# Router logits computed from transposed residual sums with mean-centred weights, scaled afterwards; MLP-to-routing pipeline reordered across PE, ACT and DVE

A Trainium2 kernel in raw Bass, reviewed for correctness before it was run.

## The reference

~~~python
import numpy as np
import jax
import jax.numpy as jnp
def _softmax(x, axis=-1):
    return jax.nn.softmax(x, axis=axis)
def _gelu(x):
    return jax.nn.gelu(x, approximate=True)
def _silu(x):
    return jax.nn.silu(x)
def _sigmoid(x):
    return jax.nn.sigmoid(x)
def _layernorm(x, axis=-1, eps=1e-05):
    m = jnp.mean(x, axis=axis, keepdims=True)
    v = jnp.var(x, axis=axis, keepdims=True)
    return (x - m) / jnp.sqrt(v + eps)
def _scatter_add(tgt, idx, src, axis=0):
    return tgt.at[idx].add(src)
def _segment_sum(src, seg, n):
    return jax.ops.segment_sum(src, seg, n)
kernel_name = 'mk_gnn_ffn_d1_gnn_r32_bd2e38'
def setup_inputs(seed: int=0):
    np.random.seed(seed)
    _w = jnp.asarray
    def _rec_inputs():
        import jax
        import jax.numpy as jnp
        _gk = jax.random.key(seed)
        x = -0.0002117 + 1 * jax.random.normal(jax.random.fold_in(_gk, 1), (3125, 256), jnp.float32)
        _s = jax.random.randint(jax.random.fold_in(_gk, 2), (25000,), 0, 3125, jnp.int32)
        _d = jax.random.randint(jax.random.fold_in(_gk, 3), (25000,), 0, 3125, jnp.int32)
        _loop = jnp.arange(3125, dtype=jnp.int32)
        src = jnp.concatenate([_s, _d, _loop])
        dst = jnp.concatenate([_d, _s, _loop])
        _o = jnp.argsort(dst, stable=True)
        src = src[_o]
        dst = dst[_o]
        return (x, src, dst)
    x, src, dst = _rec_inputs()
    def _L0_gnn_setup():
        import jax, jax.numpy as jnp
        import numpy as np
        N_NODES = 3125
        N_EDGES = 100000
        D = 256
        key = jax.random.key(seed)
        ks = jax.random.split(key, 6)
        x = jax.random.normal(ks[0], (N_NODES, D), dtype=jnp.float32)
        edge_src = jax.random.randint(ks[1], (N_EDGES,), 0, N_NODES, dtype=jnp.int32)
        edge_dst = jax.random.randint(ks[2], (N_EDGES,), 0, N_NODES, dtype=jnp.int32)
        w = jnp.ones((1,), dtype=jnp.float32) * 3.0
        W1 = jax.random.normal(ks[3], (64, D), dtype=jnp.float32) * 0.05
        W2 = jax.random.normal(ks[4], (32, 64), dtype=jnp.float32) * 0.1
        W3 = jax.random.normal(ks[5], (D, 32), dtype=jnp.float32) * 0.1
        return {'x': x, 'edge_src': edge_src, 'edge_dst': edge_dst, 'w': w, 'W1': W1, 'W2': W2, 'W3': W3}
    _L0_gnn_all = _L0_gnn_setup()
    _L0_gnn_in = {k: v for k, v in _L0_gnn_all.items() if k in ('w', 'W1', 'W2', 'W3')}
    del _L0_gnn_all
    def _L0_ffn_setup():
        import jax, jax.numpy as jnp
        import numpy as np
        E = 8
        K = 2
        D = 256
        H = 512
        DOUT = 256
        EPS = 1e-05
        key = jax.random.key(seed)
        ks = jax.random.split(key, 9)
        s = 0.02
        return {'x': jax.random.normal(ks[0], (4, 256, D), jnp.float32), 'gamma': 1.0 + 0.05 * jax.random.normal(ks[1], (D,), jnp.float32), 'beta': 0.05 * jax.random.normal(ks[2], (D,), jnp.float32), 'Wr': 0.01 * jax.random.normal(ks[3], (D, E), jnp.float32), 'br': jnp.zeros((E,), jnp.float32), 'W1': s * jax.random.normal(ks[4], (E, D, H), jnp.float32), 'b1': s * jax.random.normal(ks[5], (E, H), jnp.float32), 'W2': s * jax.random.normal(ks[6], (E, H, DOUT), jnp.float32), 'b2': s * jax.random.normal(ks[7], (E, DOUT), jnp.float32)}
    _L0_ffn_all = _L0_ffn_setup()
    _L0_ffn_in = {k: v for k, v in _L0_ffn_all.items() if k in ('gamma', 'beta', 'Wr', 'br', 'W1', 'b1', 'W2', 'b2')}
    del _L0_ffn_all
    return {'x': x, 'src': src, 'dst': dst, 'L0_gnn_w': _L0_gnn_in['w'], 'L0_gnn_W1': _L0_gnn_in['W1'], 'L0_gnn_W2': _L0_gnn_in['W2'], 'L0_gnn_W3': _L0_gnn_in['W3'], 'L0_ffn_gamma': _L0_ffn_in['gamma'], 'L0_ffn_beta': _L0_ffn_in['beta'], 'L0_ffn_Wr': _L0_ffn_in['Wr'], 'L0_ffn_br': _L0_ffn_in['br'], 'L0_ffn_W1': _L0_ffn_in['W1'], 'L0_ffn_b1': _L0_ffn_in['b1'], 'L0_ffn_W2': _L0_ffn_in['W2'], 'L0_ffn_b2': _L0_ffn_in['b2']}
def reference(x, src, dst, L0_gnn_w, L0_gnn_W1, L0_gnn_W2, L0_gnn_W3, L0_ffn_gamma, L0_ffn_beta, L0_ffn_Wr, L0_ffn_br, L0_ffn_W1, L0_ffn_b1, L0_ffn_W2, L0_ffn_b2):
    import jax
    import jax.numpy as jnp
    def _L0_gnn_ref(x, edge_src, edge_dst, w, W1, W2, W3):
        import jax, jax.numpy as jnp
        import numpy as np
        N_NODES = 3125
        N_EDGES = 100000
        D = 256
        agg = jax.ops.segment_sum(x[edge_dst], edge_src, num_segments=N_NODES)
        y = agg + w * x
        h = jax.nn.relu(jnp.einsum('nd,hd->nh', y, W1))
        h = jax.nn.relu(jnp.einsum('nh,gh->ng', h, W2))
        h = jax.nn.relu(jnp.einsum('ng,og->no', h, W3))
        return h + x
    def _L0_ffn_ref(x, gamma, beta, Wr, br, W1, b1, W2, b2):
        import jax, jax.numpy as jnp
        import numpy as np
        E = 8
        K = 2
        D = 256
        H = 512
        DOUT = 256
        EPS = 1e-05
        mu = jnp.mean(x, axis=-1, keepdims=True)
        var = jnp.mean(jnp.square(x - mu), axis=-1, keepdims=True)
        xn = (x - mu) * jax.lax.rsqrt(var + EPS) * gamma + beta
        logits = jnp.einsum('bsd,de->bse', xn, Wr) + br
        top_vals, top_idx = jax.lax.top_k(logits, K)
        w = jax.nn.softmax(top_vals, axis=-1)
        w_full = jnp.einsum('bsk,bske->bse', w, jax.nn.one_hot(top_idx, E, dtype=w.dtype))
        y = jnp.zeros(x.shape[:-1] + (DOUT,), x.dtype)
        for e in range(E):
            h = jax.nn.gelu(jnp.einsum('bsd,dh->bsh', xn, W1[e]) + b1[e], approximate=False)
            y_e = jnp.einsum('bsh,hd->bsd', h, W2[e]) + b2[e]
            y = y + y_e * w_full[..., e, None]
        return y
    x = x + _L0_gnn_ref(_layernorm(x, axis=-1), src, dst, L0_gnn_w, L0_gnn_W1, L0_gnn_W2, L0_gnn_W3)
    x = x + _L0_ffn_ref(_layernorm(x, axis=-1)[None], L0_ffn_gamma, L0_ffn_beta, L0_ffn_Wr, L0_ffn_br, L0_ffn_W1, L0_ffn_b1, L0_ffn_W2, L0_ffn_b2)[0]
    return x
_drawn_inputs = setup_inputs
def setup_inputs(seed=0):
    import zlib
    import numpy as np
    out = dict(_drawn_inputs(seed))
    spreads = {'L0_ffn_br': (0.0, 0.312)}
    factors = {'L0_ffn_gamma': 8.0,
     'L0_ffn_beta': 8.0,
     'L0_ffn_Wr': 3.117,
     'L0_ffn_b1': 22.076,
     'L0_ffn_b2': 8.0}
    for name, (base, spread) in spreads.items():
        noise = np.random.default_rng([zlib.crc32(name.encode()), seed]).standard_normal(out[name].shape)
        drawn = base * np.exp(spread * noise) if base else spread * noise
        out[name] = jnp.asarray(drawn.astype(out[name].dtype))
    for name, factor in factors.items():
        out[name] = (out[name] * factor).astype(out[name].dtype)
    return out
~~~

## The kernel before

This version passed the check below.

Parts that the change does not touch are left out, as marked.

~~~python
from contextlib import ExitStack
import concourse.bass as bass
from concourse import mybir
from concourse.alu_op_type import AluOpType as ALU
F32 = mybir.dt.float32
BF16 = mybir.dt.bfloat16
F16 = mybir.dt.float16
I32 = mybir.dt.int32
ACT = mybir.ActivationFunctionType
AX = mybir.AxisListType
P = 128
N = 3125
E = 53125
D = 256
T = 125
NT = N // T
G = 5
NG = NT // G
F1, F2 = 64, 32
EC = E // T
WD = 5
NQ = T // WD
NW = NT * NQ
CH = P
WC = WD * NT
WC2 = WC + 1
WB = 8
NBUF = 3
NC = -(-NQ // WB)
MAX_ROUNDS = -(-E // CH)
NX = 8
H = 512
KD, KH = D // P, H // P
NB = (2 * N + NX * (P - 1)) // P
MIN_QUADS = -(-(-(-2 * N // P)) // 4)
MAX_QUADS = NB // 4
EPS = 1e-5
MAGIC = 12582912.0
HALF_RANGE = 2048
NO_EDGE = -2.0e5
BIG = 3.0e38
def build(nc, x, src, dst, gnn_w, gW1, gW2, gW3, gamma, beta, Wr, br, W1, b1, W2, b2, out):
    ctx = ExitStack()
    with ctx:
        def sb(name, shape, dt, where=ctx):
            return where.enter_context(nc.sbuf_tensor(name, shape, dt))
        def sem(name):
            return ctx.enter_context(nc.semaphore(name))
        def ds(start, size):
            return bass.DynSlice(start, size)
        kl_dram = nc.dram_tensor("edge_key_lo", [E + CH, 2], F32, kind="Internal").ap()
        tok_dram = nc.dram_tensor("token_rows", [N, D], F32, kind="Internal").ap()
        pair_dram = nc.dram_tensor("pair_rows", [2 * N + NB * P, D], F32, kind="Internal").ap()
# ... lines 54 to 73 left out
        wr_gam = sb("wr_gam", [P, KD, NX], F32)
        br_sb = sb("br_sb", [T, NX], F32)
        br_bet = sb("br_bet", [T, NX], F32)
        gamT = sb("gamT", [P, KD], F32)
        betT = sb("betT", [P, KD], F32)
        w_sb = sb("w_sb", [P, 1], F32)
        tile1 = sb("tile1", [T, NT], F32)
        ex_m8 = sb("ex_m8", [T, NT, NX], F32)
        logit = sb("logit", [T, NT, NX], F32)
        wgt = sb("wgt", [T, NT, 2], F32)
        top = sb("top", [T, 12, NT], F32)
# ... lines 85 to 92 left out
        psum = ctx.enter_context(nc.psum_tensor("psum", [P, 8, 512], F32))
        acc = psum[:, 0:4, :].rearrange("p b c -> p (b c)")
        L = {n: sem("load_" + n) for n in ("dst", "src", "nextrow", "first", "small", "few", "experts")}
# ... lines 96 to 103 left out
        idx_ready, got_key = sem("idx_ready"), sem("got_key")
        rounds_ready = sem("rounds_ready")
        gW1_centred, var_ready, std_ready, rstd_ready, std_tried = sem("gW1_centred"), sem("var_ready"), sem("std_ready"), sem("rstd_ready"), sem("std_tried")
        xT_psum, xT_sb, z_psum, z_sb = sem("xT_psum"), sem("xT_sb"), sem("z_psum"), sem("z_sb")
        res_sum, zhi, zrest, zmid, zsplit = sem("res_sum"), sem("zhi"), sem("zrest"), sem("zmid"), sem("zsplit")
        keyT_psum, keyT_sb = sem("keyT_psum"), sem("keyT_sb")
        onehots, win_psum, win_sb = sem("onehots"), sem("win_psum"), sem("win_sb")
        at_in, applied, cts_pad = [[sem(f"at_in{i}_{k}") for k in range(2)] for i in range(NBUF)], sem("applied"), sem("cts_pad")
        y_ready, yT_psum, yT_sb = sem("y_ready"), sem("yT_psum"), sem("yT_sb")
        h2_psum, h2_sb, h3_psum = sem("h2_psum"), sem("h2_sb"), sem("h3_psum")
        tok_var, tok_std, tok_scale, tok_norm = sem("tok_var"), sem("tok_std"), sem("tok_scale"), sem("tok_norm")
        h3_used = sem("h3_used")
        tok_stored, tokT_psum, tokT_sb = sem("tok_stored"), sem("tokT_psum"), sem("tokT_sb")
        wr_ready, bias_psum, logit_psum = sem("wr_ready"), sem("bias_psum"), sem("logit_psum")
        bias_sb, logit_sb = sem("bias_sb"), sem("logit_sb")
        r_dve, r_pe, r_act = sem("r_dve"), sem("r_pe"), sem("r_act")
        pair_oh, pair_mm = sem("pair_oh"), sem("pair_mm")
        slots_ready, passed_ready, gcol_ready, scol_ready = sem("slots_ready"), sem("passed_ready"), sem("gcol_ready"), sem("scol_ready")
        xg_in = [sem(f"xg_in{i}") for i in range(4)]
        xgT_psum, xgT_sb, up_psum, up_sb = sem("xgT_psum"), sem("xgT_sb"), sem("up_psum"), sem("up_sb")
        w1_copied, gelu_sb = sem("w1_copied"), sem("gelu_sb")
        down_psum, down_sb = sem("down_psum"), sem("down_sb")
        scattered = [sem(f"scattered{i}") for i in range(4)]
        low_in = [sem(f"low_in{g}") for g in range(NG)]
        fin_in = [sem(f"fin_in{g}") for g in range(NG)]
# ... lines 129 to 179 left out
        b2_sb = sb("b2_sb", [P, NX, D], F32, lt)
        tok = sb("tok", [T, NT, D], F32, lt)
        xg = sb("xg", [P, 4, D], F32, lt)
        yb = sb("yb", [P, 4, D], F32, lt)
        tot = sb("tot", [P, NX, NT], F32, lt)
        blk = sb("blk", [P, 4, NX], F32, lt)
        gidx = sb("gidx", [P, NB], I32, lt)
        sidx = sb("sidx", [P, NB], I32, lt)
        ebi = sb("ebi", [1, NB], I32, lt)
        quads_i = sb("quads_i", [1, 1], I32, lt)
        mlp = ExitStack()
        y1 = sb("y1", [T, NT, F1], F32, mlp)
        y1T = sb("y1T", [F1, G, T], F32, mlp)
        stats2 = sb("stats2", [T, NT, 6], F32, mlp)
        mv2 = sb("mv2", [T, NT, 2], F32, mlp)
        std_2 = sb("std_2", [T, NT], F32, mlp)
        rstd2 = sb("rstd2", [T, NT], F32, mlp)
        shift2 = sb("shift2", [T, NT], F32, mlp)
        tokT = sb("tokT", [P, KD, G, T], F32, mlp)
        mlp.close()
        route = ExitStack()
        rt = [sb(f"rt{i}", [T, NT, NX], F32, route) for i in range(4)]
        mask = sb("mask", [T, 2, NT, NX], F32, route)
        sel = sb("sel", [T, NT, NX], BF16, route)
        pos = sb("pos", [T, 2, NT], F32, route)
        pblk = sb("pblk", [T, 2, NT], F32, route)
        pblk16 = sb("pblk16", [T, 2, NT, 2], BF16, route)
        plane16 = sb("plane16", [T, 2, NT, 2], BF16, route)
        tile16 = sb("tile16", [T, NT, 2], BF16, route)
        pairno16 = sb("pairno16", [T, 2, NT, 2], BF16, route)
        oh_lane = sb("oh_lane", [T, 2, NT, P], BF16, route)
# ... lines 211 to 236 left out
        def spread(eng, to, from_, s):
            for p0, p1 in ((0, 112), (112, T)):
                eng.dma_start(to[p0:p1], from_[p0:p1]).then_inc(s, 16)
        def load_x(eng, g):
            spread(eng, res[:, g * G:(g + 1) * G, :], x_t[:, g * G:(g + 1) * G, :], x_in[g])
        PAIRS = ((0, 2), (2, 4), (4, 5))
        Z_BANK = (7, 0, 1, 2, 4)
        IDLE_BANK = (7, 1, 2, 4, 0)
        FILLED = [len(range(i, NT, NBUF)) for i in range(NBUF)]
        SHARES = ((0, 6), (6, 12), (12, 18), (18, NT))
        H3 = (6, 7, 0)
        TURN = (1, 2)
        ALL_BUT_LAST = NT - G
        halves = ((0, 3), (3, 5))
        SET = 5
        LOW_TILES = (0, 4, 8, 12, 16)
        def at_count(r, i, par, half=1):
            return at_in[par][half], (r * FILLED[par] + i + 1) * 16
        PARTS = ((0, 12), (12, NT))
        def bank_of(c):
            return 4 + 2 * (c % 2)
        def fin(g):
            n = G * D
            flat = w1_sb[0:T].rearrange("p e k h -> p (e k h)")
            return flat[:, g * n:(g + 1) * n].rearrange("p (t d) -> p t d", t=G)
# ... lines 262 to 285 left out
        def _(sp):
# ... lines 287 to 297 left out
            sp.dma_start(wr_sb[:], Wr.rearrange("(a p) e -> p a e", p=P)).then_inc(L["few"], 16)
            sp.dma_start(w_sb[:], gnn_w.rearrange("(a b) -> a b", a=1).broadcast_to([P, 1])).then_inc(L["few"], 16)
            for to, from_ in ((gamT, gamma), (betT, beta)):
                sp.dma_start(to[:], from_.rearrange("(k p) -> p k", p=P), allow_slow_non_contiguous=True).then_inc(L["few"], 16)
            sp.dma_start(br_sb[:], br.rearrange("(a d) -> a d", a=1).broadcast_to([T, NX])).then_inc(L["few"], 16)
            sp.wait_ge(cts_pad, 1)
            sp.wait_ge(rounds_ready, 1)
            n_rounds = sp.value_load(rounds_i[0:1, 0:1], min_val=1, max_val=MAX_ROUNDS)
            with sp.Fori(0, n_rounds) as r:
                def turn(kt, i, par, first=False):
                    sp.wait_ge(win_sb, r * NT * NC + (kt + 1) * NC)
                    sp.nop(nofuse=True)
                    sp.wait_ge(applied, SET + r * NT + (0 if first else kt - 2))
                    sp.nop(nofuse=True)
                    for half, (h0, h1) in enumerate(PARTS):
# ... lines 313 to 322 left out
            sp.dma_start(w2_sb[:].rearrange("p e k h -> p (e k) h"),
                         W2.rearrange("e (k p) h -> p (e k) h", p=P)).then_inc(L["experts"], 16)
            sp.dma_start(b2_sb[:], b2.rearrange("(a e) h -> a e h", a=1).broadcast_to([P, NX, D])).then_inc(L["experts"], 16)
            for g in range(NG):
                sp.wait_ge(tok_norm, (g + 1) * G)
                spread(sp, tok_t[:, g * G:(g + 1) * G, :], tok[:, g * G:(g + 1) * G, :], tok_stored)
            sp.wait_ge(tok_stored, 32 * NG)
            sp.wait_ge(passed_ready, 1)
            def rows_written(k, g):
# ... lines 332 to 342 left out
        def _(pool):
# ... lines 344 to 353 left out
            pool.memset(hi_bias[:, 2:3], -MAGIC).then_inc(c_pool, 1)
            pool.memset(ones[:], 1.0).then_inc(c_pool, 1)
            pool.memset(eps[:], EPS).then_inc(c_pool, 1)
            pool.memset(eps2[:], EPS * EPS).then_inc(c_pool, 1)
# ... lines 358 to 414 left out
            pool.wait_ge(slots_ready, 1)
            pool.wait_ge(tok_stored, 32 * NG)
            for j in range(4):
                gather_column(j, j)
# ... lines 419 to 428 left out
        def _(act):
# ... lines 430 to 440 left out
            def copy_gW1T():
                act.wait_ge(gW1_psum, 1)
                act.copy(gW1T[:].rearrange("p k f -> p (k f)"), psum[:, 7, 0:2 * F1]).then_inc(c_act, 1)
            def copy_weights():
                act.wait_ge(c_pe, 1)
                act.copy(gW2T[:], psum[0:F1, 7, 2 * F1:2 * F1 + F2]).then_inc(c_act, 1)
                act.wait_ge(c_more, 2)
                act.copy(gW3T[0:F2, :], psum[0:F2, 7, 160:160 + D]).then_inc(c_act, 1)
                act.copy(b1T[:].rearrange("p e c -> p (e c)"), psum[:, 7, 416:416 + NX * KH]).then_inc(c_act, 1)
            def copy_xT(g):
                if g >= 2:
                    act.wait_ge(z_psum, g - 1)
                for i, (t0, t1) in enumerate(PAIRS):
                    n, k = (t1 - t0) * KD * T, g * len(PAIRS) + i
                    act.wait_ge(xT_psum, k + 1)
                    act.copy(xT[:, g % 2, i, 0:n], psum[:, 5 + k % 2, 0:n]).then_inc(xT_sb, 1)
            def deviation(g):
                act.wait_ge(var_ready, g + 1)
                act.activation(std[:, g * G:(g + 1) * G], mv[:, g * G:(g + 1) * G, 1], ACT.Sqrt,
                               bias=eps[0:T, :]).then_inc(std_ready, 1)
            def scale_z(g):
# ... lines 462 to 467 left out
                act.wait_ge(z_sb, (g + 1) * G)
                act.copy(z3[:, grp, 0, :], z[:, grp, :]).then_inc(zhi, 1)
            def copy_mid(g):
                act.wait_ge(zrest, g + 1)
                act.copy(z3[:, g * G:(g + 1) * G, 1, :], zres[:, g * G:(g + 1) * G, :]).then_inc(zmid, 1)
            for g in range(NG + 2):
                if g < NG:
# ... lines 475 to 486 left out
            with act.Fori(0, n_rounds) as r:
                for i, (w0, w1) in enumerate(((0, 4 * T), (4 * T, NW))):
                    act.wait_ge(keyT_psum, r * 4 + 2 + i + 1)
                    act.copy(keyT[:, 1, w0:w1, :], psum[:, 6 + i, 0:w1 - w0].unsqueeze(2).broadcast_to(
                        [P, w1 - w0, 2])).then_inc(keyT_sb, 1)
                def window(kt, par, c):
                    nw = min(WB, NQ - c * WB)
                    nb, wb = (2, WB // 2) if nw == WB else (1, nw)
                    bank = bank_of(c)
                    act.wait_ge(win_psum, 1 + r * NT * NC + kt * NC + c + 1)
                    d0 = c * WB * WD
                    act.copy(cts[:, par, :, d0:d0 + nw * WD].rearrange("p h (b d) -> p b h d", b=nb),
                             psum[:, bank:bank + nb, 0:wb * WC].rearrange("p b (d h) -> p b h d", h=NT)).then_inc(win_sb, 1)
                def tile(kt, i, par):
# ... lines 501 to 511 left out
            def relu_y(g):
                for h, (t0, t1) in enumerate(halves):
                    act.wait_ge(yT_psum, g * 2 + h + 1)
                    act.activation(y1T[:, t0:t1, :].rearrange("p t n -> p (t n)"), psum[0:F1, 4 + h, 0:(t1 - t0) * T],
                                   ACT.Relu).then_inc(yT_sb, 1)
            def relu_h2(g):
                for h, (t0, t1) in enumerate(halves):
                    act.wait_ge(h2_psum, g * 2 + h + 1)
                    act.activation(h2T[0:F2, t0:t1, :].rearrange("p t n -> p (t n)"), psum[0:F2, 4 + h, 0:(t1 - t0) * T],
                                   ACT.Relu).then_inc(h2_sb, 1)
            def deviation2(g):
                act.wait_ge(tok_var, g + 1)
                act.activation(std_2[:, g * G:(g + 1) * G], mv2[:, g * G:(g + 1) * G, 1], ACT.Sqrt,
                               bias=eps2[0:T, :], scale=1.0 + EPS).then_inc(tok_std, 1)
            def normalise2(g):
                act.wait_ge(tok_scale, g + 1)
                for t in range(g * G, (g + 1) * G):
                    act.activation(tok[:, t, :], res[:, t, :], ACT.Identity, bias=shift2[:, t:t + 1],
                                   scale=rstd2[:, t:t + 1]).then_inc(tok_norm, 1)
            def copy_tokT(g):
                for t in range(G):
                    act.wait_ge(tokT_psum, g * G + t + 1)
                    act.copy(tokT[:, :, t, :], psum[:, TURN[(g * G + t) % len(TURN)], 0:KD * T].rearrange(
                        "p (k n) -> p k n", k=KD)).then_inc(tokT_sb, 1)
            act.wait_ge(L["few"], 80)
            for k in range(KD):
                last = act.activation(wr_gam[:, k, :], wr_sb[:, k, :], ACT.Copy, scale=gamT[:, k:k + 1])
            last.then_inc(wr_ready, 1)
            relu_y(0)
            relu_h2(0)
            for k in range(NG + 1):
                if k + 1 < NG:
                    relu_y(k + 1)
                if k >= 1:
                    deviation2(k - 1)
                    normalise2(k - 1)
                if k + 1 < NG:
                    relu_h2(k + 1)
                if k >= 1:
                    if k >= 2:
                        act.wait_ge(logit_psum, k - 1)
                    copy_tokT(k - 1)
            act.wait_ge(r_dve, 1)
            act.activation(top[:, 3, :], top[:, 3, :], ACT.Exp).then_inc(r_act, 1)
            act.wait_ge(L["experts"], 48)
            act.wait_ge(slots_ready, 1)
            def copy_w1(b, j):
                e = act.value_load(ebi[0:1, ds(b, 1)], min_val=0, max_val=NX - 1)
                if not (static(b) and b < 2):
                    act.wait_ge(up_psum, b - 1)
                act.copy(w1_now[:, j % 2, :, :].rearrange("p k h -> p (k h)"),
                         w1_sb[:, ds(e, 1), :, :].rearrange("p a k h -> p (a k h)")).then_inc(w1_copied, 1)
            copy_w1(0, 0)
            def block(b, j, i, last):
                if not (last and j == 3):
                    copy_w1(b + 1, j + 1)
                act.wait_ge(up_sb, b + 1)
                if not (static(b) and b < 2):
                    act.wait_ge(down_psum, b - 1)
                act.activation(hT[:, j % 2, :, :].rearrange("p k n -> p (k n)"),
                               up[:, j % 2, :, :].rearrange("p k n -> p (k n)"), ACT.Gelu).then_inc(gelu_sb, 1)
            all_blocks(act, middle_quads(act), block)
            for g in range(NG):
                act.wait_ge(fin_done, g + 1)
                spread(act, out_t[:, g * G:(g + 1) * G, :], res[:, g * G:(g + 1) * G, :], out_stored)
            act.wait_ge(out_stored, 32 * NG)
        @block.tensor
        def _(pe):
            def keep_going(n, bank, c0):
                for _ in range(n):
                    pe.matmul(psum[:, bank, c0:c0 + 3 * P], later[:], later[:].unsqueeze(1).broadcast_to([P, 3, P]),
                              start=(bank != 3), stop=True, skip_group_check=(bank == 3))
            def turn_first_weights():
                pe.wait_ge(gW1_centred, 1)
                for k in range(KD):
                    last = pe.transpose(psum[:, 7, k * F1:(k + 1) * F1], gW1_sb[:, k * P:(k + 1) * P], ident[0:F1, 0:F1])
                last.then_inc(gW1_psum, 1)
            def turn_weights():
                pe.wait_ge(L["small"], 48)
                pe.wait_ge(z_sb, G)
                pe.transpose(psum[0:F1, 7, 2 * F1:2 * F1 + F2], gW2_sb[:], ident[0:F2, 0:F2])
                for k in range(KD):
                    pe.transpose(psum[0:F2, 7, 160 + k * P:160 + (k + 1) * P], gW3_sb[:, k, :], ident[:])
# ... lines 595 to 607 left out
            def first_layer(g):
                for i, (t0, t1) in enumerate(PAIRS):
                    pe.wait_ge(xT_sb, g * len(PAIRS) + i + 1)
                    if g >= 1:
                        keep_going(2, IDLE_BANK[g], 0)
# ... lines 613 to 618 left out
            def crossing_rows():
                pe.wait_ge(crossing, 2)
                for g in range(NG):
                    grp = slice(g * T, (g + 1) * T)
                    pe.matmul(psum[0:T, g, 0:EC + 1], crossed[:, grp], dst16[:], start=True, stop=True)
                    pe.matmul(psum[0:T, g, EC + 1:EC + 2], passed[:, grp], one16[:], start=True, stop=True).then_inc(rows_psum, 1)
            pe.wait_ge(c_dve, 2)
            keep_going(14, 7, 0)
# ... lines 627 to 634 left out
            pe.wait_ge(unsorted_dve, 1)
            pe.matmul(psum[:, 3, 0:1], ones[0:T, :], inv[:, 2:3], start=True, stop=True).then_inc(unsorted_pe, 1)
            first_layer(1)
            pe.wait_ge(start_dve, 1)
# ... lines 639 to 643 left out
            pe.wait_ge(size_dve, 1)
            pe.matmul(psum[0:1, 3, 0:NG], largest_size[:], ident[0:NG, 0:NG], start=True, stop=True).then_inc(size_pe, 1)
            turn_x_rows(3)
            first_layer(3)
# ... lines 648 to 660 left out
            with pe.Fori(0, n_rounds) as r:
# ... lines 662 to 699 left out
                def tile(kt, i, par):
                    for c in range(NC):
                        window(kt, par, c, False)
                        apply(kt - 2, i if par == 2 else i - 1, (par + 1) % NBUF, c)
                later_tiles(pe, tile)
                for kt in (NT - 2, NT - 1):
# ... lines 706 to 710 left out
            pe.wait_ge(L["few"], 80)
            def keep_at_it(n):
                for _ in range(n):
                    pe.matmul(psum[:, 3, 3 * P:4 * P], later[:], later[:], start=False, stop=True, skip_group_check=True)
            def turn_y(g):
                pe.wait_ge(y_ready, g + 1)
                if g >= 1:
                    pe.wait_ge(h2_sb, 2 * g)
                for h, (t0, t1) in enumerate(halves):
                    for t in range(t0, t1):
                        last = pe.transpose(psum[0:F1, 4 + h, (t - t0) * T:(t - t0 + 1) * T], y1[:, g * G + t, :], ident[0:T, 0:T])
                    last.then_inc(yT_psum, 1)
            def second_layer(g):
                for h, (t0, t1) in enumerate(halves):
                    pe.wait_ge(yT_sb, g * 2 + h + 1)
                    pe.matmul(psum[0:F2, 4 + h, 0:(t1 - t0) * T], gW2T[:], y1T[:, t0:t1, :].rearrange("p t n -> p (t n)"),
                              start=True, stop=True).then_inc(h2_psum, 1)
            def third_layer(g):
                for i in range(len(H3)):
                    if g >= 1:
                        pe.wait_ge(h3_used, (g - 1) * len(H3) + i + 1)
                    for t in range(2 * i, min(2 * i + 2, G)):
                        pe.wait_ge(h2_sb, g * 2 + (1 if t < 3 else 2))
                        c = (t % 2) * D
                        last = pe.matmul(psum[0:T, H3[i], c:c + D], h2T[:, t, :], gW3T[:], start=True, stop=True)
                    last.then_inc(h3_psum, 1)
            def turn_tokens(g):
                for t in range(G):
                    i = g * G + t
                    pe.wait_ge(tok_norm, i + 1)
                    if i >= len(TURN):
                        pe.wait_ge(tokT_sb, i + 1 - len(TURN))
                    for k in range(KD):
                        last = pe.transpose(psum[:, TURN[i % len(TURN)], k * T:(k + 1) * T], tok[:, i, k * P:(k + 1) * P], ident[0:T, 0:T])
                    last.then_inc(tokT_psum, 1)
                    if g == 0 and t == 0:
                        pe.wait_ge(bias_sb, 1)
                    if g < NG - 1:
                        keep_at_it(3)
            def logits(g):
                if g == 0:
                    pe.wait_ge(bias_sb, 1)
                if g == NG - 1:
                    pe.wait_ge(logit_sb, 1)
                for t in range(G):
                    pe.wait_ge(tokT_sb, g * G + t + 1)
                    c = P + (g * G + t) * NX
                    for k in range(KD):
                        last = pe.matmul(psum[0:T, 3, c:c + NX], tokT[:, k, t, :], wr_gam[:, k, :], start=(k == 0), stop=(k == KD - 1))
                    if t < G - 1:
                        keep_at_it(2)
                last.then_inc(logit_psum, 1)
            turn_y(0)
            second_layer(0)
            for k in range(NG + 2):
                if k + 1 < NG:
                    turn_y(k + 1)
                if 0 <= k - 2:
                    logits(k - 2)
                if k == 0:
                    pe.wait_ge(y_ready, NG)
                    pe.wait_ge(wr_ready, 1)
                    for i in range(KD):
                        last = pe.matmul(psum[0:T, 3, P - NX:P], betT[:, i:i + 1].broadcast_to([P, T]), wr_sb[:, i, :],
                                         start=(i == 0), stop=(i == KD - 1))
                    last.then_inc(bias_psum, 1)
                if k < NG:
                    third_layer(k)
                if k + 1 < NG:
                    second_layer(k + 1)
                if 0 <= k - 1 < NG:
                    turn_tokens(k - 1)
            pe.wait_ge(r_dve, 2)
            selv = sel[:].rearrange("p t e -> p (t e)")
            pe.matmul(psum[0:T, 4, 0:NT * NX], later[0:T, 0:T], selv, start=True, stop=True)
            pe.matmul(psum[:, 5, 0:NT * NX], ones16[0:T, :], selv, start=True, stop=True).then_inc(r_pe, 1)
            pe.matmul(psum[:, 6, 0:2 * NB], ones16[0:1, :], zeros16[:, 0:2 * NB], start=True, stop=True)
            for k in range(2):
                pe.wait_ge(pair_oh, k + 1)
                for t in range(NT):
                    last = pe.matmul(psum[:, 6, 0:2 * NB].rearrange("p (v b) -> p v b", v=2), oh_lane[:, k, t, :],
                                     oh_val[:, k, :, t, :], start=False, stop=True, skip_group_check=True)
                last.then_inc(pair_mm, 1)
            pe.wait_ge(L["experts"], 48)
            pe.wait_ge(slots_ready, 1)
            def turn_x(b, j, i):
                pe.wait_ge(xg_in[j], 16 * (i + 1))
                if not (static(b) and b < 2):
                    pe.wait_ge(xgT_sb, b - 1)
                for k in range(KD):
                    last = pe.transpose(psum[:, 6 + j % 2, k * P:(k + 1) * P], xg[:, j, k * P:(k + 1) * P], ident[:])
                last.then_inc(xgT_psum, 1)
            def up_mm(b, j):
                pe.wait_ge(w1_copied, b + 1)
                pe.wait_ge(xgT_sb, b + 1)
                if not (static(b) and b < 2):
                    pe.wait_ge(up_sb, b - 1)
                for c in range(KH):
# ... lines 809 to 813 left out
            def down_mm(b, j):
                e = pe.value_load(ebi[0:1, ds(b, 1)], min_val=0, max_val=NX - 1)
                pe.wait_ge(gelu_sb, b + 1)
                if not (static(b) and b < 2):
                    pe.wait_ge(down_sb, b - 1)
                for k in range(KH):
# ... lines 820 to 833 left out
        def _(dve):
# ... lines 835 to 842 left out
            dve.wait_ge(c_pool, 2)
            dve.tensor_scalar(ident[:], iota[:], part[:], None, ALU.is_equal).then_inc(c_dve, 1)
            dve.tensor_scalar(later[:], iota[:], part[:], None, ALU.is_gt).then_inc(c_dve, 1)
            done(dve.memset(one16[:], 1.0))
# ... lines 847 to 920 left out
            def rest_of_hi(g):
                grp = slice(g * G, (g + 1) * G)
                dve.wait_ge(zhi, g + 1)
                dve.tensor_tensor(zres[:, grp, :], z[:, grp, :], z3[:, grp, 0, :], ALU.subtract).then_inc(zrest, 1)
            def rest_of_mid(g):
                grp = slice(g * G, (g + 1) * G)
                dve.wait_ge(zmid, g + 1)
                dve.tensor_tensor(z3[:, grp, 2, :], zres[:, grp, :], z3[:, grp, 1, :], ALU.subtract).then_inc(zsplit, 1)
            rest_of_hi(0)
            moments(3)
# ... lines 931 to 958 left out
            with dve.Fori(0, n_rounds) as r:
                start(r)
                dve.wait_ge(got_key, (r + 1) * 16 * NG)
                for i, (w0, w1) in enumerate(((0, 4 * T), (4 * T, NW))):
                    dve.wait_ge(keyT_psum, r * 4 + i + 1)
                    shape = [P, w1 - w0, 2]
                    dve.tensor_tensor(keyT[:, 0, w0:w1, :], psum[:, 4 + i, 0:w1 - w0].unsqueeze(2).broadcast_to(shape),
                                      key_thr[:, w0:w1].unsqueeze(2).broadcast_to(shape), ALU.subtract).then_inc(keyT_sb, 1)
                done(dve.tensor_scalar(start_f[:, 0:NG], start_f[:, 0:NG], float(CH), float(E), ALU.add, ALU.min))
                settle()
# ... lines 969 to 995 left out
            for t in range(NT):
                dve.tensor_scalar(res[:, t, :], res[:, t, :], scale[:, 0, t:t + 1], scale[:, 1, t:t + 1],
                                  ALU.mult, ALU.add).then_inc(res_sum, 1)
            dve.wait_ge(res_sum, NT)
            dve.wait_ge(applied, SET + n_rounds * NT)
            def y_group(g):
                dve.scalar_tensor_tensor(y1[:, g * G:(g + 1) * G, :].rearrange("p t f -> p (t f)"),
                                         z[:, g * G:(g + 1) * G, :].rearrange("p t f -> p (t f)"), w_sb[0:T, :],
                                         acc[0:T, g * G * F1:(g + 1) * G * F1], ALU.mult, ALU.add).then_inc(y_ready, 1)
            def residual_group(g):
                for i in range(len(H3)):
                    dve.wait_ge(h3_psum, g * len(H3) + i + 1)
                    for t in range(2 * i, min(2 * i + 2, G)):
                        c = (t % 2) * D
                        last = dve.scalar_tensor_tensor(res[:, g * G + t, :], psum[0:T, H3[i], c:c + D], 0.0,
                                                        res[:, g * G + t, :], ALU.max, ALU.add)
                    last.then_inc(h3_used, 1)
                dve.wait_ge(h3_used, (g + 1) * len(H3))
            def moments2(g):
                for t in range(g * G, (g + 1) * G):
                    done(dve.bn_stats(stats2[:, t, :], res[:, t, :]))
                settle()
                for t in range(g * G, (g + 1) * G):
                    last = dve.bn_aggr(mv2[:, t, :], stats2[:, t, :])
                last.then_inc(tok_var, 1)
            def scales2(g):
                grp = slice(g * G, (g + 1) * G)
                dve.wait_ge(tok_std, g + 1)
                done(dve.reciprocal(rstd2[:, grp], std_2[:, grp]))
                settle()
                dve.scalar_tensor_tensor(shift2[:, grp], mv2[:, grp, 0], -1.0, rstd2[:, grp], ALU.mult, ALU.mult).then_inc(tok_scale, 1)
            for g in range(NG):
                y_group(g)
            dve.wait_ge(bias_psum, 1)
            dve.tensor_tensor(br_bet[:], psum[0:T, 3, P - NX:P], br_sb[:], ALU.add).then_inc(bias_sb, 1)
            dve.wait_ge(bias_sb, 1)
            for k in range(NG + 1):
                if k >= 1:
                    scales2(k - 1)
                if k < NG:
                    residual_group(k)
                    moments2(k)
            def top_two(t0, t1):
                ts, n = slice(t0, t1), t1 - t0
                shape = [T, n, NX]
                def over_experts(v):
                    return v.unsqueeze(2).broadcast_to(shape)
                def largest(v, m, a):
                    done(dve.tensor_reduce(m, v, AX.X, ALU.max))
                    settle()
                    done(dve.tensor_tensor(rt[0][:, ts, :], v, over_experts(m), ALU.is_equal))
                    settle()
                    done(dve.tensor_tensor(rt[1][:, ts, :], rt[0][:, ts, :], ex_m8[:, ts, :], ALU.mult))
                    settle()
                    done(dve.tensor_reduce(a, rt[1][:, ts, :], AX.X, ALU.min))
                    settle()
                def chosen(k, a):
                    done(dve.tensor_tensor(mask[:, k, ts, :], ex_m8[:, ts, :], over_experts(a), ALU.is_equal))
                dve.tensor_tensor(logit[:, ts, :], psum[0:T, 3, P + t0 * NX:P + t1 * NX].rearrange("p (t e) -> p t e", e=NX),
                                  br_bet[:].unsqueeze(1).broadcast_to(shape), ALU.add).then_inc(logit_sb, 1)
                dve.wait_ge(logit_sb, 1 if t0 == 0 else 2)
                largest(logit[:, ts, :], top[:, 0, ts], top[:, 1, ts])
                chosen(0, top[:, 1, ts])
                settle()
                done(dve.scalar_tensor_tensor(rt[2][:, ts, :], mask[:, 0, ts, :], -BIG, logit[:, ts, :], ALU.mult, ALU.add))
                settle()
                largest(rt[2][:, ts, :], top[:, 2, ts], top[:, 4, ts])
                done(dve.tensor_tensor(top[:, 5, ts], top[:, 1, ts], top[:, 4, ts], ALU.min))
                done(dve.tensor_tensor(top[:, 6, ts], top[:, 1, ts], top[:, 4, ts], ALU.max))
                settle()
                chosen(0, top[:, 5, ts])
                chosen(1, top[:, 6, ts])
                settle()
            dve.wait_ge(logit_psum, NG - 1)
            top_two(0, ALL_BUT_LAST)
            dve.wait_ge(logit_psum, NG)
            top_two(ALL_BUT_LAST, NT)
            dve.tensor_tensor(top[:, 3, :], top[:, 2, :], top[:, 0, :], ALU.subtract).then_inc(r_dve, 1)
            dve.tensor_tensor(sel[:], mask[:, 0, :, :], mask[:, 1, :, :], ALU.add).then_inc(r_dve, 1)
            dve.wait_ge(r_pe, 1)
            total = psum[:, 5, 0:NT * NX].rearrange("p (t e) -> p t e", e=NX)
            for e in range(NX):
                done(dve.tensor_tensor_scan(tot[:, e, :], ones[:, 0:NT], total[:, :, e], 0.0, ALU.mult, ALU.add))
            settle()
            floor_of(blk[:, 0, :], tot[:, :, NT - 1], P - 0.5, 1.0 / P)
            done(dve.tensor_tensor_scan(blk[:, 1, :], ones[:, 0:NX], blk[:, 0, :], 0.0, ALU.mult, ALU.add))
            settle()
            done(dve.tensor_tensor(blk[:, 2, :], blk[:, 1, :], blk[:, 0, :], ALU.subtract))
            settle()
# ... lines 1085 to 1089 left out
            settle()
            done(dve.tensor_tensor(rt[3][:], rt[2][:], blk[0:T, 3, :].unsqueeze(1).broadcast_to([T, NT, NX]), ALU.add))
            settle()
            for k in range(2):
# ... lines 1094 to 1099 left out
            def twice(v):
                return v.unsqueeze(len(v.shape)).broadcast_to(list(v.shape) + [2])
            done(dve.tensor_copy(pblk16[:], twice(pblk[:])))
            done(dve.tensor_copy(tile16[:], twice(tile1[:])))
            for k in range(2):
                done(dve.tensor_scalar(pairno16[:, k, :, :], ones[0:T, 0:2 * NT].rearrange("p (t w) -> p t w", w=2),
                                       pair_no[:, k:k + 1], None, ALU.mult))
            done(dve.scalar_tensor_tensor(plane16[:], twice(pblk[:]), -float(P), twice(pos[:]), ALU.mult, ALU.add))
            settle()
            for k in range(2):
                def over(v, n):
                    return v.unsqueeze(2).broadcast_to([T, NT, n // 2, 2])
                def counts(n):
                    return count_up[0:T, 0:n].rearrange("p (n w) -> p n w", w=2).unsqueeze(1).broadcast_to([T, NT, n // 2, 2])
# ... lines 1114 to 1170 left out
            dve.wait_ge(L["experts"], 48)
            def add_low_rows(t0, t1):
                dve.wait_ge(low_in[t0 // G], 32)
                for t in range(t0, t1):
                    if t > t0 and t % G == 0:
# ... lines 1176 to 1222 left out
_INS = ['x', 'src', 'dst', 'L0_gnn_w', 'L0_gnn_W1', 'L0_gnn_W2', 'L0_gnn_W3', 'L0_ffn_gamma', 'L0_ffn_beta',
        'L0_ffn_Wr', 'L0_ffn_br', 'L0_ffn_W1', 'L0_ffn_b1', 'L0_ffn_W2', 'L0_ffn_b2']
_OUTS = [((N, D), 'float32')]
def kernel(**inputs):
# ... lines 1227 to 1232 left out
    for name in _INS:
        a = _np.ascontiguousarray(inputs[name])
        arrays[f"in_{name}_dram"] = a
        args.append(nc.dram_tensor(f"in_{name}_dram", a.shape, _mybir.dt.from_np(a.dtype), kind="ExternalInput").ap())
    for i, (shape, dtype) in enumerate(_OUTS):
        dt = _mybir.dt.from_np(_np.dtype(dtype))
        args.append(nc.dram_tensor(f"out_{i}_dram", shape, dt, kind="ExternalOutput").ap())
# ... lines 1240 to 1243 left out
~~~

## The change

The router no longer waits for normalised tokens. PE transposes the raw residual rows as soon as DVE has produced them and multiplies them by router weights whose mean over D has been removed. DVE then scales each logit by the token's reciprocal deviation and adds the folded bias. This takes the deviation and normalise steps off the path to the logits, shortens the PE pipeline by one stage, and lets the first two groups' top-two selection run early.

~~~diff
--- before.py
+++ after.py
@@ -112,9 +112,9 @@
         y_ready, yT_psum, yT_sb = sem("y_ready"), sem("yT_psum"), sem("yT_sb")
         h2_psum, h2_sb, h3_psum = sem("h2_psum"), sem("h2_sb"), sem("h3_psum")
         tok_var, tok_std, tok_scale, tok_norm = sem("tok_var"), sem("tok_std"), sem("tok_scale"), sem("tok_norm")
         h3_used = sem("h3_used")
-        tok_stored, tokT_psum, tokT_sb = sem("tok_stored"), sem("tokT_psum"), sem("tokT_sb")
+        tok_stored, resT_psum, resT_sb = sem("tok_stored"), sem("resT_psum"), sem("resT_sb")
         wr_ready, bias_psum, logit_psum = sem("wr_ready"), sem("bias_psum"), sem("logit_psum")
         bias_sb, logit_sb = sem("bias_sb"), sem("logit_sb")
         r_dve, r_pe, r_act = sem("r_dve"), sem("r_pe"), sem("r_act")
         pair_oh, pair_mm = sem("pair_oh"), sem("pair_mm")
@@ -194,9 +194,9 @@
         mv2 = sb("mv2", [T, NT, 2], F32, mlp)
         std_2 = sb("std_2", [T, NT], F32, mlp)
         rstd2 = sb("rstd2", [T, NT], F32, mlp)
         shift2 = sb("shift2", [T, NT], F32, mlp)
-        tokT = sb("tokT", [P, KD, G, T], F32, mlp)
+        resT = sb("resT", [P, KD, G, T], F32, mlp)
         mlp.close()
         route = ExitStack()
         rt = [sb(f"rt{i}", [T, NT, NX], F32, route) for i in range(4)]
         mask = sb("mask", [T, 2, NT, NX], F32, route)
@@ -245,9 +245,9 @@
         FILLED = [len(range(i, NT, NBUF)) for i in range(NBUF)]
         SHARES = ((0, 6), (6, 12), (12, 18), (18, NT))
         H3 = (6, 7, 0)
         TURN = (1, 2)
-        ALL_BUT_LAST = NT - G
+        EARLY_GROUPS = 2
         halves = ((0, 3), (3, 5))
         SET = 5
         LOW_TILES = (0, 4, 8, 12, 16)
         def at_count(r, i, par, half=1):
@@ -527,13 +527,13 @@
                 act.wait_ge(tok_scale, g + 1)
                 for t in range(g * G, (g + 1) * G):
                     act.activation(tok[:, t, :], res[:, t, :], ACT.Identity, bias=shift2[:, t:t + 1],
                                    scale=rstd2[:, t:t + 1]).then_inc(tok_norm, 1)
-            def copy_tokT(g):
+            def copy_resT(g):
                 for t in range(G):
-                    act.wait_ge(tokT_psum, g * G + t + 1)
-                    act.copy(tokT[:, :, t, :], psum[:, TURN[(g * G + t) % len(TURN)], 0:KD * T].rearrange(
-                        "p (k n) -> p k n", k=KD)).then_inc(tokT_sb, 1)
+                    act.wait_ge(resT_psum, g * G + t + 1)
+                    act.copy(resT[:, :, t, :], psum[:, TURN[(g * G + t) % len(TURN)], 0:KD * T].rearrange(
+                        "p (k n) -> p k n", k=KD)).then_inc(resT_sb, 1)
             act.wait_ge(L["few"], 80)
             for k in range(KD):
                 last = act.activation(wr_gam[:, k, :], wr_sb[:, k, :], ACT.Copy, scale=gamT[:, k:k + 1])
             last.then_inc(wr_ready, 1)
@@ -542,16 +542,16 @@
             for k in range(NG + 1):
                 if k + 1 < NG:
                     relu_y(k + 1)
                 if k >= 1:
-                    deviation2(k - 1)
                     normalise2(k - 1)
                 if k + 1 < NG:
                     relu_h2(k + 1)
-                if k >= 1:
-                    if k >= 2:
-                        act.wait_ge(logit_psum, k - 1)
-                    copy_tokT(k - 1)
+                if k < NG:
+                    if k >= 1:
+                        act.wait_ge(logit_psum, k)
+                    copy_resT(k)
+                    deviation2(k)
             act.wait_ge(r_dve, 1)
             act.activation(top[:, 3, :], top[:, 3, :], ACT.Exp).then_inc(r_act, 1)
             act.wait_ge(L["experts"], 48)
             act.wait_ge(slots_ready, 1)
@@ -733,54 +733,55 @@
                         pe.wait_ge(h2_sb, g * 2 + (1 if t < 3 else 2))
                         c = (t % 2) * D
                         last = pe.matmul(psum[0:T, H3[i], c:c + D], h2T[:, t, :], gW3T[:], start=True, stop=True)
                     last.then_inc(h3_psum, 1)
-            def turn_tokens(g):
+            def turn_sums(g):
                 for t in range(G):
                     i = g * G + t
-                    pe.wait_ge(tok_norm, i + 1)
+                    pe.wait_ge(h3_used, g * len(H3) + t // 2 + 1)
                     if i >= len(TURN):
-                        pe.wait_ge(tokT_sb, i + 1 - len(TURN))
+                        pe.wait_ge(resT_sb, i + 1 - len(TURN))
                     for k in range(KD):
-                        last = pe.transpose(psum[:, TURN[i % len(TURN)], k * T:(k + 1) * T], tok[:, i, k * P:(k + 1) * P], ident[0:T, 0:T])
-                    last.then_inc(tokT_psum, 1)
-                    if g == 0 and t == 0:
-                        pe.wait_ge(bias_sb, 1)
-                    if g < NG - 1:
-                        keep_at_it(3)
+                        last = pe.transpose(psum[:, TURN[i % len(TURN)], k * T:(k + 1) * T], res[:, i, k * P:(k + 1) * P], ident[0:T, 0:T])
+                    last.then_inc(resT_psum, 1)
+                    if t == 0:
+                        if g == 0:
+                            pe.wait_ge(bias_sb, 1)
+                        else:
+                            pe.wait_ge(logit_sb, g)
+                    keep_at_it(3)
             def logits(g):
-                if g == 0:
-                    pe.wait_ge(bias_sb, 1)
-                if g == NG - 1:
-                    pe.wait_ge(logit_sb, 1)
                 for t in range(G):
-                    pe.wait_ge(tokT_sb, g * G + t + 1)
+                    pe.wait_ge(resT_sb, g * G + t + 1)
                     c = P + (g * G + t) * NX
                     for k in range(KD):
-                        last = pe.matmul(psum[0:T, 3, c:c + NX], tokT[:, k, t, :], wr_gam[:, k, :], start=(k == 0), stop=(k == KD - 1))
+                        last = pe.matmul(psum[0:T, 3, c:c + NX], resT[:, k, t, :], wr_gam[:, k, :], start=(k == 0), stop=(k == KD - 1))
                     if t < G - 1:
                         keep_at_it(2)
                 last.then_inc(logit_psum, 1)
             turn_y(0)
             second_layer(0)
-            for k in range(NG + 2):
+            for k in range(NG + 1):
                 if k + 1 < NG:
                     turn_y(k + 1)
-                if 0 <= k - 2:
-                    logits(k - 2)
+                if k >= 1:
+                    logits(k - 1)
                 if k == 0:
                     pe.wait_ge(y_ready, NG)
                     pe.wait_ge(wr_ready, 1)
                     for i in range(KD):
                         last = pe.matmul(psum[0:T, 3, P - NX:P], betT[:, i:i + 1].broadcast_to([P, T]), wr_sb[:, i, :],
                                          start=(i == 0), stop=(i == KD - 1))
+                    for i in range(KD):
+                        last = pe.matmul(psum[:, 3, P - 2 * NX:P - NX], ones[:], wr_gam[:, i, :],
+                                         start=(i == 0), stop=(i == KD - 1))
                     last.then_inc(bias_psum, 1)
                 if k < NG:
                     third_layer(k)
                 if k + 1 < NG:
                     second_layer(k + 1)
-                if 0 <= k - 1 < NG:
-                    turn_tokens(k - 1)
+                if k < NG:
+                    turn_sums(k)
             pe.wait_ge(r_dve, 2)
             selv = sel[:].rearrange("p t e -> p (t e)")
             pe.matmul(psum[0:T, 4, 0:NT * NX], later[0:T, 0:T], selv, start=True, stop=True)
             pe.matmul(psum[:, 5, 0:NT * NX], ones16[0:T, :], selv, start=True, stop=True).then_inc(r_pe, 1)
@@ -1026,16 +1027,20 @@
                 dve.scalar_tensor_tensor(shift2[:, grp], mv2[:, grp, 0], -1.0, rstd2[:, grp], ALU.mult, ALU.mult).then_inc(tok_scale, 1)
             for g in range(NG):
                 y_group(g)
             dve.wait_ge(bias_psum, 1)
-            dve.tensor_tensor(br_bet[:], psum[0:T, 3, P - NX:P], br_sb[:], ALU.add).then_inc(bias_sb, 1)
-            dve.wait_ge(bias_sb, 1)
-            for k in range(NG + 1):
-                if k >= 1:
-                    scales2(k - 1)
-                if k < NG:
-                    residual_group(k)
-                    moments2(k)
+            done(dve.tensor_tensor(br_bet[:], psum[0:T, 3, P - NX:P], br_sb[:], ALU.add))
+            for k in range(KD):
+                last = dve.scalar_tensor_tensor(wr_gam[:, k, :], psum[:, 3, P - 2 * NX:P - NX], -1.0 / D, wr_gam[:, k, :],
+                                                ALU.mult, ALU.add)
+            last.then_inc(bias_sb, 1)
+            def scale_logits(g):
+                grp, c = slice(g * G, (g + 1) * G), P + g * G * NX
+                settle()
+                dve.wait_ge(tok_scale, g + 1)
+                dve.wait_ge(logit_psum, g + 1)
+                dve.tensor_tensor(logit[:, grp, :], psum[0:T, 3, c:c + G * NX].rearrange("p (t e) -> p t e", e=NX),
+                                  rstd2[:, grp].unsqueeze(2).broadcast_to([T, G, NX]), ALU.mult).then_inc(logit_sb, 1)
             def top_two(t0, t1):
                 ts, n = slice(t0, t1), t1 - t0
                 shape = [T, n, NX]
                 def over_experts(v):
@@ -1050,11 +1055,11 @@
                     done(dve.tensor_reduce(a, rt[1][:, ts, :], AX.X, ALU.min))
                     settle()
                 def chosen(k, a):
                     done(dve.tensor_tensor(mask[:, k, ts, :], ex_m8[:, ts, :], over_experts(a), ALU.is_equal))
-                dve.tensor_tensor(logit[:, ts, :], psum[0:T, 3, P + t0 * NX:P + t1 * NX].rearrange("p (t e) -> p t e", e=NX),
-                                  br_bet[:].unsqueeze(1).broadcast_to(shape), ALU.add).then_inc(logit_sb, 1)
-                dve.wait_ge(logit_sb, 1 if t0 == 0 else 2)
+                dve.wait_ge(logit_sb, t1 // G)
+                done(dve.tensor_tensor(logit[:, ts, :], logit[:, ts, :], br_bet[:].unsqueeze(1).broadcast_to(shape), ALU.add))
+                settle()
                 largest(logit[:, ts, :], top[:, 0, ts], top[:, 1, ts])
                 chosen(0, top[:, 1, ts])
                 settle()
                 done(dve.scalar_tensor_tensor(rt[2][:, ts, :], mask[:, 0, ts, :], -BIG, logit[:, ts, :], ALU.mult, ALU.add))
@@ -1065,12 +1070,20 @@
                 settle()
                 chosen(0, top[:, 5, ts])
                 chosen(1, top[:, 6, ts])
                 settle()
-            dve.wait_ge(logit_psum, NG - 1)
-            top_two(0, ALL_BUT_LAST)
-            dve.wait_ge(logit_psum, NG)
-            top_two(ALL_BUT_LAST, NT)
+            for k in range(NG):
+                if k >= 1:
+                    scales2(k - 1)
+                if k == EARLY_GROUPS + 1:
+                    top_two(0, EARLY_GROUPS * G)
+                if k >= 1:
+                    scale_logits(k - 1)
+                residual_group(k)
+                moments2(k)
+            scales2(NG - 1)
+            scale_logits(NG - 1)
+            top_two(EARLY_GROUPS * G, NT)
             dve.tensor_tensor(top[:, 3, :], top[:, 2, :], top[:, 0, :], ALU.subtract).then_inc(r_dve, 1)
             dve.tensor_tensor(sel[:], mask[:, 0, :, :], mask[:, 1, :, :], ALU.add).then_inc(r_dve, 1)
             dve.wait_ge(r_pe, 1)
             total = psum[:, 5, 0:NT * NX].rearrange("p (t e) -> p t e", e=NX)
~~~

## The check

The check is the build for the chip, then a run in the instruction-level simulator with its race detector on. The run must end, and the outputs must be finite and agree with the reference within bounds. The ways it can end:

A. it passes
B. a data race: two accesses to the same memory (SBUF, PSUM or DRAM) that nothing orders, a PSUM bank conflict among them
C. a semaphore race: a wait that different increments can meet, or an increment or clear that is not ordered with a wait and can change what the wait sees
D. deadlock or hang: instructions wait on each other for ever, whether the build finds the cycle, the simulator stops, or the run times out
E. NaN or inf turns up in an output or on the way
F. wrong values: finite, but they differ from the reference by more than the check allows
G. a read of memory that was never written or still holds another tile's data, or an access out of bounds
H. the build refuses the kernel: no space, an operand or instruction that the hardware rules do not allow, or a check of the builder such as low-precision accumulation
I. the chip stops the program with an error

## The review, before the run

**Algebra.** `(x-mu)·wg` equals `x·(wg-mean(wg))`. The `ones[:]` matmuls put the sum over D of `wr_gam` on all 128 partitions at bank 3 columns 112:120. DVE forms `-1/D * sum + wr_gam`. `br_bet` still holds `beta@Wr + br` and is added after the scaling by `rstd2`. Residual means are small against their deviations and everything is fp32, so cancellation is mild. A top-two flip is improbable.

**wr_gam.** ACT writes it (`wr_ready`), PE sums it (`bias_psum`), and DVE rewrites it in place (`bias_sb`). PE waits for `bias_sb` in `turn_sums(0)`, before any `logits`. Safe.

**Bank 3.** The two bias groups run one after the other and are closed. Logits use columns 128..327 and the filler uses 384..511. DVE reads group g-1 in `scale_logits(g-1)`. PE's next bank 3 write is the filler in `turn_sums(g)`, behind `pe.wait_ge(logit_sb, g)`. Between them PE writes only banks 6, 7, 0, 4, 5 and a TURN bank. Safe.

**Banks 1 and 2.** Tile i waits for `resT_sb >= i-1`, which is right for two banks. The earlier accumulator contents are released by `y_ready` reaching NG.

**res and resT.** Tile t waits for `h3_used >= 3g + t//2 + 1`, which matches the pairs in `residual_group`. `copy_resT(k)` waits for `logit_psum >= k`, so the previous group's matmuls have read the buffer.

**Cycles.** At trip k, PE runs turn_y(k+1), logits(k-1), third_layer(k), second_layer(k+1), turn_sums(k). ACT runs relu_y(k+1), normalise2(k-1), relu_h2(k+1), copy_resT(k), deviation2(k). DVE runs scales2(k-1), scale_logits(k-1), residual_group(k), moments2(k). Each wait points to an earlier item. Final counts are logit_psum 5, logit_sb 5, resT_sb 25, h3_used 15 and tok_scale 5. Each of these semaphores has one producing engine. No deadlock or semaphore race found.

**Shared SBUF, early top_two.** `mlp.close()` precedes `route`, so the two scopes share bytes. `top_two(0, 10)` writes parts of rt and mask, ending near byte 4320, inside y1 groups 0 to 3. DVE has already waited for third_layer(2), which follows turn_y(3) on PE. Group 4 of y1 starts at byte 5120 and is untouched. Safe.

**Shared SBUF, end of the phase: the least trusted place.** Ignoring padding, the mlp tensors lie as follows:
- y1 0..6400
- y1T to 8900
- stats2 to 9500
- mv2 to 9700
- std_2 to 9800
- rstd2 9800..9900
- shift2 9900..10000
- resT from 10000

In route, the tensors before `oh_lane` take about 6300 bytes. `oh_lane[:, 0]` then covers about 6300..12700, over both rstd2 and shift2. Padding of tens of bytes does not change this.

`normalise2(4)` on ACT reads `bias=shift2[:, t:t + 1]` and `scale=rstd2[:, t:t + 1]`. Previously it incremented `tok_norm`, `turn_tokens(4)` waited for that, `logits(4)` followed, and DVE waited for `logit_psum` NG. So those reads finished before DVE wrote any routing data.

`turn_sums` no longer waits for `tok_norm`. Now `logits(4)` depends only on `copy_resT(4)`, which ACT issues before `normalise2(4)`. DVE's visible waits after `scales2(4)` are logit_psum 5, its own tok_scale, logit_sb and link_late, and r_pe 1. None follows `normalise2(4)`.

Groups 0 to 3 remain covered, because ACT runs normalise2(3) before copy_resT(4).

The edge that could rescue this is DVE waiting for `r_act`, which ACT raises after the last normalise. No such wait appears before the one-hot loop. The exponentials feed the pair weights, not the one-hots, so that wait probably sits in the elided lines after `oh_lane` is written. The SP route through `tok_stored` reaches Pool, not DVE, before that point.

ACT would normally finish first, so values should be right. The read and the overwrite are still unordered, which a race detector reports.

**Other rules.** `scale_logits` has one PSUM input. The in-place STT has one PSUM and one SBUF input. `ones[:]` is fully written. resT has the size of the buffer it replaces. No uninitialised read seen.

Chances: A 0.31, B 0.60, C 0.02, D 0.02, E 0.005, F 0.025, G 0.01, H 0.005, I 0.005.

Forecast: B

## The result

The version failed with a data race.

~~~text
RaceCondition: Single-core race (core 0)
WRITE(oh_lane) without proper synchronization with prior op READ(shift2) which is Activation instruction #246, but this WRITE is only synchronized with Activation instructions through #245.
Prior Instruction I-1560 : ACT Activation wait:S[tok_scale]>=5 out=[dt.float32@tok_set+5120:[[6400, 125], [1, 256]]] in=[dt.float32@res_set+5120:[[6400, 125], [1, 256]], dt.float32@shift2_set+20:[[25, 125], [1, 1]], dt.float32@rstd2_set+20:[[25, 125], [1, 1]], 0] func=ActivationFunctionType.Identity  update:S[tok_norm]++1
Current Instruction I-5359 : DVE TensorTensor wait:S[link_late]>=94 out=[dt.bfloat16@oh_lane_set:[[6400, 125], [1, 3200]]] in=[dt.bfloat16@count_up_set:[[128, 125], [0, 25], [1, 128]], dt.bfloat16@plane16_set:[[100, 125], [2, 25], [0, 64], [1, 2]]] op=AluOpType.is_equal  update:S[link_late]++1
~~~

## The repair

A later version passed the same check. Against the failing version:

~~~diff
--- before.py
+++ after.py
@@ -1080,18 +1080,19 @@
                     scale_logits(k - 1)
                 residual_group(k)
                 moments2(k)
             scales2(NG - 1)
             scale_logits(NG - 1)
             top_two(EARLY_GROUPS * G, NT)
             dve.tensor_tensor(top[:, 3, :], top[:, 2, :], top[:, 0, :], ALU.subtract).then_inc(r_dve, 1)
             dve.tensor_tensor(sel[:], mask[:, 0, :, :], mask[:, 1, :, :], ALU.add).then_inc(r_dve, 1)
             dve.wait_ge(r_pe, 1)
+            dve.wait_ge(tok_norm, NT)
             total = psum[:, 5, 0:NT * NX].rearrange("p (t e) -> p t e", e=NX)
             for e in range(NX):
                 done(dve.tensor_tensor_scan(tot[:, e, :], ones[:, 0:NT], total[:, :, e], 0.0, ALU.mult, ALU.add))
             settle()
             floor_of(blk[:, 0, :], tot[:, :, NT - 1], P - 0.5, 1.0 / P)
             done(dve.tensor_tensor_scan(blk[:, 1, :], ones[:, 0:NX], blk[:, 0, :], 0.0, ALU.mult, ALU.add))
             settle()
             done(dve.tensor_tensor(blk[:, 2, :], blk[:, 1, :], blk[:, 0, :], ALU.subtract))
             settle()
~~~

## Why

**The fault.** The change removed the ordering of ACT's last normalise calls before DVE's reuse of their operands. `mlp.close()` comes before `route = ExitStack()`, so the two groups of tensors lie on the same SBUF bytes.

Counted per partition without padding, the mlp tensors run y1 0 to 6400, y1T to 8900, stats2 to 9500, mv2 to 9700, std_2 to 9800, rstd2 to 9900 and shift2 to 10000. On the route side, `rt` through `pairno16` take 6300 bytes. The half `oh_lane[:, 0]` is 25 × 128 bf16, or 6400 bytes, so it covers about 6300 to 12700. Both `rstd2` and `shift2` lie inside it.

**The lost edge.** Before the change, `turn_tokens(4)` waited for `pe.wait_ge(tok_norm, i + 1)`, up to 25. The chain then ran through `tokT_psum`, `copy_tokT(4)`, `logits(4)` and `logit_psum` 5 to DVE. DVE could not go past its wait on `logit_psum` 5, and so could not reach the `oh_lane` writes, until all of `normalise2(4)` had finished.

After the change, `turn_sums` transposes `res` and waits on `h3_used`, not on `tok_norm`. ACT's order on trip 4 is `copy_resT(4)`, then `deviation2(4)`, and on trip 5 `normalise2(4)`. DVE's latest tie to ACT is `dve.wait_ge(tok_std, g + 1)` in `scales2(4)`, raised by `deviation2(4)`. After it DVE waits on `tok_scale` and `logit_sb`, which DVE raises itself. It also waits on `logit_psum` 5, which reaches back only to `copy_resT(4)`, and on `r_pe`, which PE raises after DVE's own `r_dve`.

**The message.** The prior instruction writes `tok_set+5120`, and 5120 / 256 is tile 20. It reads `shift2_set+20` and waits for `tok_scale` 5, so it is the first call of `normalise2(4)`. The checker says the write is ordered only through ACT #245 and the read is #246. By the printed ACT order, #245 should be `deviation2(4)`; that identification is inferred. The current instruction writes `oh_lane_set` from offset 0 over 3200 elements, which is the k = 0 half.

Groups 0 to 3 are safe: `normalise2(3)` precedes `copy_resT(4)` on ACT, and `logit_psum` 5 depends on that copy.

**The repair.** The one added line, `dve.wait_ge(tok_norm, NT)`, removes the fault. `normalise2` raises `tok_norm` once per tile, so NT = 25 is reached only when the last call has completed. The line stands before every `oh_lane` write.

The route writes visible ahead of it are `rt`, `mask` and `sel`. They end at byte 5200, inside y1, whose readers are already ordered. The wait cannot close a cycle, because ACT needs only `tok_scale` 5 for these calls, and DVE has raised that in `scales2(4)`.

This is a real ordering edge on the completion of the reading instruction, so it cures the race and does not merely quiet the check. The transposed sums, the centred weights and the early `top_two` are untouched, and with this one line the version passes.

**Not settled.** The message names `shift2`; the same instruction also reads `rstd2`, which the layout puts under the same write, but no separate report shows that. Whether the failing version's values would have been right was not run.

## On a chip

It could do harm: the skill's architecture overview calls unsynchronised access by two engines to the same memory a real hazard, and here one-hot data over `shift2` or `rstd2` would corrupt the normalised rows of tiles 20 to 24 that feed the experts. By the code, DVE runs a long chain of top-two and scan work before `oh_lane` while ACT has five short calls left, so ACT would probably win; no chip run is shown.

## The review in hindsight

The review was right and chose B. The deciding step was to lay both scopes out in bytes and then ask what still ordered the last group: "`turn_sums` no longer waits for `tok_norm`", followed by the list of DVE's remaining waits, "None follows `normalise2(4)`." The tensors, the group and the read-then-overwrite direction all match the tool's report. The remaining doubt, a wait on `r_act` in lines left out, was stated as such; the run shows that no such edge covers the `oh_lane` write.

There are two small flaws. "Now `logits(4)` depends only on `copy_resT(4)`" is followed by a list of waits taken after `scales2(4)`, so the wait inside it, `dve.wait_ge(tok_std, g + 1)`, is left out. That is DVE's latest edge from ACT, through `deviation2(4)`. It still stops one instruction short of the race, so the conclusion holds. And "those reads finished before DVE wrote any routing data" is too wide: the old `top_two(0, ALL_BUT_LAST)` wrote parts of `rt` and `mask` after `logit_psum` 4, with no wait for `normalise2(4)`. The statement holds for the `oh_lane` writes, which are the ones that matter here.

## What to carry to other kernels

When a change takes a producer off the critical path, list every wait that used to pass through it; one of them may also have been the guard for reusing SBUF. For scopes that share bytes, compute the offsets and find, for the last access to each old tensor on each engine, a semaphore raised at the completion of that instruction, or of a later one whose completion implies it (for a compute instruction, a trailing nop or a later DMA by itself does not), and waited on before the first overwrite. Check the last trip separately: here earlier groups were covered by engine order and only the final group had lost its edge.
